# A change to a kernel

A Trainium2 kernel in raw Bass. Each change is traced through the code before it is run; then its result is given, and at the end why.

## The inputs

From the reference program:

~~~python
kernel_name = 'mk_xattn_ffn_d1_seqx_r4_10a197'
~~~

The reference program's inputs, by name, type and shape:

~~~text
x: float32 [16, 112, 256]
ctx_1024: float32 [16, 375, 256]
L0_xattn_w_sim: float32 [768]
L0_xattn_b_sim: float32 [1]
L0_xattn_W_qv: float32 [1024, 256]
L0_xattn_b_qv: float32 [256]
L0_ffn_ln1_w: float32 [4, 256]
L0_ffn_ln2_w: float32 [4, 256]
L0_ffn_wq: float32 [4, 256, 1024]
L0_ffn_wk: float32 [4, 256, 256]
L0_ffn_wv: float32 [4, 256, 256]
L0_ffn_wo: float32 [4, 1024, 256]
L0_ffn_wr: float32 [4, 256, 8]
L0_ffn_wg: float32 [4, 8, 256, 512]
L0_ffn_wu: float32 [4, 8, 256, 512]
L0_ffn_wd: float32 [4, 8, 512, 256]
~~~

## The kernel

This version passes the check below. Parts that the changes do not touch are left out, as marked.

~~~python
from contextlib import ExitStack
import concourse.bass as bass
from concourse import mybir
ALU = mybir.AluOpType
ACT = mybir.ActivationFunctionType
AX_X = mybir.AxisListType.X
F32 = mybir.dt.float32
BF16 = mybir.dt.bfloat16
U32 = mybir.dt.uint32
I32 = mybir.dt.int32
B, S, D = 16, 112, 256
CTX = 375
CR = 125
CB = CTX // CR
L, NH, NKV, HD = 4, 16, 4, 64
FF, E, TOPK = 512, 8, 2
KD = D // 128
GB = 4
GN = GB * S
# ... lines 20 to 24 left out
SLOT = 128
DECS = 5
PARTS = ((0, 9), (9, 16))
PN = max(z - a for a, z in PARTS)
WHOLE = -(-(PARTS[0][1] * S * TOPK - E * (SLOT - 1)) // SLOT)
NT = B * S * TOPK // SLOT + E - 1
TILES = ((NT + 1) // 2, NT // 2)
FIRST = PARTS[0][1] * S * TOPK // SLOT + E
NK = NT - E
MA = PARTS[0][1] * S // SLOT
MB = ((B - PARTS[0][1]) * S + SLOT - 1) // SLOT
HROWS = NT * SLOT
assert NT % 2 == 1 and WHOLE % 2 == 0
DX = D + 4
# ... lines 39 to 42 left out
C_ID, C_H = 0, 128
# ... lines 44 to 59 left out
def constants():
# ... lines 61 to 74 left out
    c[:, C_M:C_M + MA] = SLOT * (1 + np.arange(MA))
    c[:, C_T:C_T + NK] = np.arange(NK)
    c[:, C_G:C_G + E] = SLOT * (WHOLE + np.arange(E))
    c[:, C_TRI:C_END] = (np.arange(E)[None, :] <= np.arange(E)[:, None]).reshape(-1)
    for j in range(2):
        for part, n in ((0, 64), (1, S - 64)):
            row = 64 * part + np.arange(n)[:, None]
            c[64 * j:64 * j + n, C_ROWS + part * S:C_ROWS + part * S + S] = t[None, :] == row
            c[64 * j:64 * j + n, C_CAUSAL + part * S:C_CAUSAL + part * S + S] = np.where(t[None, :] < row, np.float32(NEG), np.float32(0))
    c[:, C_H:C_H + PN] = -0.5
    return c
class Steps:
    def __init__(self, engine, sem, base):
        self.engine, self.sem, self.base, self.n = engine, sem, base, 0
    def __call__(self, instruction):
        self.n += 1
        instruction.then_inc(self.sem, 1)
        self.engine.wait_ge(self.sem, self.base + self.n)
def xattn_ffn(nc, x, ctx_1024, w_sim, b_sim, W_qv, b_qv, ln1_w, ln2_w, wq, wk, wv, wo, wr, wg, wu, wd, const, out):
    with ExitStack() as stack:
        def sb(name, shape, dt=F32):
            return stack.enter_context(nc.sbuf_tensor(name, shape, dt))
        def sem(name):
            return stack.enter_context(nc.semaphore(name))
# ... lines 99 to 105 stand in the diff
        wd_s = arena[:, 16384:24576]
        at = [0]
        def part(width, p=128):
            at[0] += width
            assert at[0] <= 24576
# ... lines 111 to 136 left out
        y_in = sb("y_in", [S, 2, TOPK, D])
# ... lines 138 to 145 left out
        xe = [sb(f"xe{u}", [128, DX])[:, :] for u in range(2)]
        res_l = qk[0:S, 0:B * D].rearrange("p (b d) -> p b d", b=B)
        v_s = sb("v_s", [S, GB, NKV * HD])
        parena = sb("parena", [128, NH * S])
        prob = parena[0:S, :].rearrange("q (n k) -> q n k", n=NH)
        tarena = sb("tarena", [128, NKV * GN])
        probT = tarena[0:S, :].rearrange("k (n t) -> k n t", n=NKV)
        y_late = [arena[0:S, i * TOPK * D:(i + 1) * TOPK * D].rearrange("p (k d) -> p k d", k=TOPK) for i in range(B - PARTS[0][1])]
# ... lines 154 to 160 stand in the diff
        hidT = hidG[0].rearrange("p (c t) -> p c t", c=4)
        rope = [sb(f"rope{i}", [128, GN]) for i in range(2)]
# ... lines 163 to 165 left out
        ident = cst[:, C_ID:C_ID + 128]
# ... lines 167 to 179 left out
        route = sb("route", [S, (4 * PN * TOPK + 1) * E + PN * TOPK])
# ... lines 181 to 183 left out
        hot_all, jump_all, mask_all = (route_part(PN * TOPK * E) for _ in range(3))
        rank_all = route_part((PN * TOPK + 1) * E)
        idxf_all = route_part(PN * TOPK)
        oh_b = [sb(f"oh_b{h}", [S, (z - a) * TOPK + 2, E], BF16) for h, (a, z) in enumerate(PARTS)]
# ... lines 188 to 190 left out
        whole, over, first, jump = (sb(n, [S, E]) for n in ("whole", "over", "first", "jump"))
        posf = sb("posf", [S, PN * TOPK])
        posn = sb("posn", [S, PN * TOPK], U32)
        pos = sb("pos", [S, B, TOPK], U32)
        pos_x = sb("pos_x", [S, B, TOPK], U32)
        wts = sb("wts", [S, B, TOPK])
        tef = sb("tef", [1, NK - WHOLE, 2 * E])
        tes = sb("tes", [1, NK - WHOLE])
        tew = sb("tew", [1, NK - WHOLE])
# ... lines 200 to 210 left out
        ps = stack.enter_context(nc.psum_tensor("ps", [128, 8, 512], F32))
        ld_const, ld_const2, ld_xw, ld_ln = sem("ld_const"), sem("ld_const2"), sem("ld_xw"), sem("ld_ln")
        ld_dec = [sem(f"ld_dec{i}") for i in range(DECS)]
        ld_x = [sem(f"ld_x{i}") for i in range(4)]
        ld_wq = sem("ld_wq")
        ld_wo, ld_wv, ld_mw, ld_raw, aw_ready = (sem(n) for n in ("ld_wo", "ld_wv", "ld_mw", "ld_raw", "aw_ready"))
        ld_xe = [sem(f"ld_xe{i}") for i in range(2)]
# ... lines 218 to 223 stand in the diff
        scattered = [sem(f"scattered{i}") for i in range(2)]
        c_bf, z_ready = sem("c_bf"), sem("z_ready")
        enc_ready, xT_done, decT_ready, encT_ready, e3_ready = (sem(n) for n in ("enc_ready", "xT_done", "decT_ready", "encT_ready", "e3_ready"))
        sim_done, max_ready, exp_done, rec_ready, attn_ready, aT_done, aT_ready, hq_done, hq_ready = (sem(n) for n in (
            "sim_done", "max_ready", "exp_done", "rec_ready", "attn_ready", "aT_done", "aT_ready", "hq_done", "hq_ready"))
        bt_top, bt_exp, bt_row, bt_col, hc_ready, wm_ready = (sem(n) for n in (
            "bt_top", "bt_exp", "bt_row", "bt_col", "hc_ready", "wm_ready"))
        eh_ready, xb_ready, p_done, r_ready, x_ready = (sem(n) for n in ("eh_ready", "xb_ready", "p_done", "r_ready", "x_ready"))
        p_v, p_qk, p_sc, p_pt, p_ot, p_wo, p_t2, p_lg, p_t1, p_rt = (sem(n) for n in (
            "p_v", "p_qk", "p_sc", "p_pt", "p_ot", "p_wo", "p_t2", "p_lg", "p_t1", "p_rt"))
        a_v, a_exp, a_pt, a_ot, a_sq1, a_xn1, a_t1, a_sq2, a_t2, a_rt = (sem(n) for n in (
            "a_v", "a_exp", "a_pt", "a_ot", "a_sq1", "a_xn1", "a_t1", "a_sq2", "a_t2", "a_rt"))
        d_rope, d_max, d_norm, d_wo, d_lg, d_x, d_yr, d_oh, d_rt, d_pos, d_te, d_out, d_gate = (sem(n) for n in (
            "d_rope", "d_max", "d_norm", "d_wo", "d_lg", "d_x", "d_yr", "d_oh", "d_rt", "d_pos", "d_te", "d_out", "d_gate"))
        m_tx, m_g, m_u, m_th, m_dn, moe_done = (sem(n) for n in ("m_tx", "m_g", "m_u", "m_th", "m_dn", "moe_done"))
        m_xT, m_tanh, m_hT = (sem(n) for n in ("m_xT", "m_tanh", "m_hT"))
        m_r, m_h, m_y, m_z = (sem(n) for n in ("m_r", "m_h", "m_y", "m_z"))
        dv, dm, dx, passed = sem("dv"), sem("dm"), sem("dx"), sem("passed")
        g_eps, g_r1, g_r2, g_rope = (sem(n) for n in ("g_eps", "g_r1", "g_r2", "g_rope"))
        var_ready, factors_ready = ([sem(f"{n}{i}") for i in ("e", "o")] for n in ("var", "factors"))
        ZP = 112
        zero = tarena[0:ZP, 0:5 * DX].rearrange("p (r d) -> p r d", r=5)
        rows = ZP * 5
        ZERO_STORES = HROWS // rows
        assert HROWS % rows == 0
# ... lines 249 to 251 left out
        def alone(engine):
            engine.sem_inc(passed, 1)
# ... lines 254 to 259 left out
        def _(sp):
# ... lines 261 to 286 left out
            def layer_of(a, l):
                return a[l] if isinstance(l, int) else a[bass.ds(l, 1)].rearrange("a r c -> (a r) c")
# ... lines 289 to 295 left out
                quarter = layer_of(wo, l).rearrange("(p j i d) n -> j d p i n", p=2, j=2, i=4)[j]
                sp.dma_start(wo_s[64 * j:64 * j + 64, 4 * p:4 * p + 4, :], quarter[:, p]).then_inc(ld_wo, 16)
# ... lines 298 to 308 stand in the diff
            load_dec(7)
            load_dec(8)
# ... lines 311 to 322 left out
            def layer_io(l, last):
# ... lines 324 to 329 left out
                def load_tile(T, u, peeled=False):
                    if not peeled:
                        sp.wait_ge(m_r, l * NT + T - 1)
                        alone(sp)
                    sp.dma_start(xe[u], sorted_x[bass.ds((NT - 1) * SLOT - T * SLOT, SLOT), :]).then_inc(ld_xe[u], 16)
                def store_tile(T, u):
# ... lines 336 to 356 stand in the diff
                    sp.dma_start(out[gs].rearrange("b s d -> s b d"), x_sb[:, gs, 0:D]).then_inc(st_out, 16)
                def between(piece):
# ... lines 359 to 365 left out
                sp.wait_ge(scattered[0], (l + 1) * 16 * PARTS[0][1] * TOPK)
                load_tile(0, 0, True)
                load_tile(1, 1, True)
# ... lines 369 to 396 stand in the diff
                        store_rows(0)
                if last:
# ... lines 399 to 404 left out
        def _(pool):
            pool.memset(tarena[:, :], 0.0).then_inc(z_ready, 1)
# ... lines 407 to 411 left out
            assert ZERO_FROM >= 0
            eps = Steps(pool, g_eps, 0)
            def norm_factors(out, var, at=0):
                width = var.shape[-1]
                alone(pool)
# ... lines 417 to 432 left out
            def arrange_weights(n):
                pool.wait_ge(ld_raw, n * 16 * 2)
                alone(pool)
                for k in range(KD):
                    for h in range(2):
                        for a in range(2):
                            for p in range(2):
                                src = raw[:, k, 0:NH * HD].rearrange("x (p j i h a d) -> x p h a i j d", p=2, j=2, i=4, h=2, a=2)[:, p, h, a]
                                dst = wqk_s[:, k, 2 + 4 * p:6 + 4 * p, :].rearrange("x i (j a h d) -> x h a i j d", j=2, a=2, h=2)[:, h, a]
                                pool.tensor_copy(dst, src)
                            src = raw[:, k, NH * HD:(NH + NKV) * HD].rearrange("x (p j h a d) -> x h a p j d", p=2, j=2, h=2, a=2)[:, h, a]
                            dst = wqk_s[:, k, 0:2, :].rearrange("x p (j a h d) -> x h a p j d", j=2, a=2, h=2)[:, h, a]
                            last = pool.tensor_copy(dst, src)
                last.then_inc(aw_ready, 1)
            def gather(l, b):
                if b >= 2:
                    pool.wait_ge(d_yr, l * B + b - 1)
                alone(pool)
                for k in range(TOPK):
                    pool.indirect_dma_start(
                        out=y_in[:, b % 2, k, :], out_offset=None,
                        in_=sorted_y[0:FIRST * SLOT, :] if b < PARTS[0][1] else sorted_y,
                        in_offset=bass.IndirectOffsetOnAxis(ap=pos[:, b, k:k + 1], axis=0)).then_inc(gathered[b % 2], 16)
# ... lines 456 to 459 left out
            def out_factors(l, h):
                a, z = PARTS[h]
# ... lines 462 to 467 left out
            def stored(l, tiles):
                for u in range(2):
                    pool.wait_ge(st_ye[u], (l - 1) * 16 * TILES[u] + (tiles + 1 - u) // 2 * 16 + 16)
            SOONER = (3, 7)
            def attention(l):
                for b in range(B):
# ... lines 474 to 476 left out
                    if l and b + LEAD + 1 < B:
                        if b + LEAD + 1 == PARTS[0][1]:
# ... lines 479 to 487 left out
                    if b == PARTS[0][1]:
                        out_factors(l, 0)
            def scatter(h, b):
                for k in range(TOPK):
                    pool.indirect_dma_start(
                        out=sorted_x if h == 0 else sorted_x[0:HROWS - WHOLE * SLOT, :],
                        out_offset=bass.IndirectOffsetOnAxis(ap=pos_x[:, b, k:k + 1], axis=0),
                        in_=x_sb[:, b, :], in_offset=None).then_inc(scattered[h], 16)
            def scatter_first(l, a, z):
                if a == 0:
                    pool.wait_ge(d_pos, l * 2 + 1)
                    alone(pool)
                for b in range(a, z):
                    scatter(0, b)
            def move_rows(l):
                scatter_first(l, SOONER[1], PARTS[0][1])
                out_factors(l, 1)
                pool.wait_ge(d_pos, l * 2 + 2)
# ... lines 506 to 511 stand in the diff
                    gather(l, b)
                in_factors(l, 0)
# ... lines 514 to 519 left out
            for i in range(-4, B + 4):
# ... lines 521 to 536 left out
                if ZERO_FROM <= i < B:
                    n = i - ZERO_FROM
                    pool.dma_start(sorted_x[rows * n:rows * n + rows, :].rearrange("(r p) d -> p r d", p=ZP), zero).then_inc(st_zero, 16)
# ... lines 540 to 549 left out
            for b in range(PARTS[0][1]):
                gather(L, b)
            stored(L, NT)
            for b in range(PARTS[0][1], B):
                i = b - PARTS[0][1]
                for k in range(TOPK):
                    pool.indirect_dma_start(
                        out=y_late[i][:, k, :], out_offset=None, in_=sorted_y,
                        in_offset=bass.IndirectOffsetOnAxis(ap=pos[:, b, k:k + 1], axis=0)).then_inc(late[i], 16)
        @block.tensor
        def _(pe):
            pe.wait_ge(ld_const, 16)
            def turn(b):
                pe.wait_ge(ld_dec[b % DECS], (b // DECS + 1) * 16)
                for k in range(KD):
                    for c in range(CB):
                        last = pe.transpose(ps[:, k, c * CR:c * CR + CR],
                                            dec[b % DECS][:, c, :].rearrange("p (m k) -> p k m", k=KD)[:, k], ident[0:CR, 0:CR])
                    last.then_inc(xT_done, 1)
                pe.wait_ge(enc_ready, b + 1)
                for k in range(KD):
                    last = pe.transpose(ps[:, 2, k * S:k * S + S],
                                        enc[:, b, :].rearrange("p (m k) -> p k m", k=KD)[:, k], ident[0:S, 0:S])
# ... lines 573 to 581 left out
            def batt_rows(m):
                pe.wait_ge(max_ready, 4 * m + 4)
                return pe.transpose(ps[0:2, 4, BT_ROW:BT_ROW + S], simmax[:, 2 * m:2 * m + 2], ident[0:S, 0:S])
            def batt_columns(m):
# ... lines 586 to 588 left out
                return pe.transpose(ps[0:S, 4, BT_COL:BT_COL + 2], batt_row, ident[0:2, 0:2])
# ... lines 590 to 612 left out
            def project(b, half):
# ... lines 614 to 621 left out
                pieces = [(hqT[:, b % 4, k, :], wqv[:, 2 + k, :]) for k in range(KD)]
# ... lines 623 to 628 left out
            def norm_turn(l, g, k, bank, at):
                if k == 0:
                    pe.wait_ge(a_xn1, l * B + 2 * g + 2)
                for u in range(2):
                    last = pe.transpose(ps[:, bank, at + u * S:at + u * S + S],
                                        xn1[:, u, :].rearrange("p (m k) -> p k m", k=KD)[:, k], ident[0:S, 0:S])
# ... lines 635 to 666 left out
            def layer(l, last_layer):
                def turn_probs(b, unit):
# ... lines 669 to 673 left out
                    for i in range(4):
                        last = pe.transpose(ps[0:S, 4 + j, i * S:i * S + S], prob[:, p * 8 + j * 4 + i, :], ident[0:S, 0:S])
# ... lines 676 to 687 left out
                def turn_x(b):
                    pe.wait_ge(d_wo, l * B + b + 1)
                    for k in range(KD):
                        last = pe.transpose(ps[:, 7, k * S:k * S + S],
                                            x_sb[:, b, 0:D].rearrange("p (m k) -> p k m", k=KD)[:, k], ident[0:S, 0:S])
# ... lines 693 to 706 left out
                def count_rows(h, bank):
                    pe.wait_ge(d_oh, l * 2 + h + 1)
                    N = (PARTS[h][1] - PARTS[h][0]) * TOPK
# ... lines 710 to 713 left out
                        pe.matmul(ps[0:S, bank, RANKS + n * E:RANKS + out_w], ones_b[:, :], hot[:, E:E + out_w - n * E],
                                  start=False, stop=False)
# ... lines 716 to 722 stand in the diff
                        last = pe.transpose(ps[:, bank, k * SLOT:k * SLOT + SLOT],
                                            xe[u][:, 0:D].rearrange("p (m k) -> p k m", k=KD)[:, k], ident)
                    last.then_inc(m_tx, 1)
                def up(T, u, e, w, bank, done):
                    for k in range(KD):
# ... lines 728 to 750 stand in the diff
                    return pe.value_load(tile_e[0:1, bass.ds(T, 1)], min_val=0, max_val=E - 1)
                def early_turns(T):
                    n = l + 1
                    if T == AHEAD + 3:
# ... lines 755 to 757 left out
                    if T == AHEAD + 7:
                        norm_turn(n, 1, 0, 5, 256)
                    if T == AHEAD + 8:
                        pe.wait_ge(a_t1, n * B + 3)
                        norm_turn(n, 1, 1, 5, 256)
                def early_heads(T):
                    n, m = l + 1, T - AHEAD - 3
# ... lines 765 to 771 left out
                def iteration(b):
                    g, odd = b // 2, b % 2
                    more = g + 1 < NP
                    if b:
# ... lines 776 to 793 left out
                        if b == B - 1:
                            pe.wait_ge(ld_mw, (l + 1) * 16 * 3 * E)
                            pe.wait_ge(d_te, l * 2 + 1)
                            e0, e1 = expert_of(0), expert_of(1)
# ... lines 798 to 803 left out
                    else:
# ... lines 805 to 807 left out
                        elif more:
                            heads_of(l, g + 1, 2, 0)
                        else:
                            up(0, 0, e0, wg_s, 0, m_g)
# ... lines 812 to 820 left out
                    elif odd:
                        up(0, 0, e0, wu_s, 1, m_u)
# ... lines 823 to 829 left out
                    else:
                        pe.wait_ge(a_exp, l * 32 + 2 * b + 2)
                        if odd:
                            up(1, 1, e1, wg_s, 2, m_g)
# ... lines 834 to 847 left out
                def tile(T, u, n, first=False, early=False, end=False, count=False):
                    e = expert_of(T)
                    if not first:
# ... lines 851 to 856 stand in the diff
                    if early:
                        early_turns(T)
                    up(T, u, e, wu_s, 2 * u + 1, m_u)
                    if first:
                        turn_x(B - 1)
                    if not end:
                        turn_tile(T + 1, 1 - u, n)
                    if early:
                        early_heads(T)
# ... lines 866 to 880 stand in the diff
                tile(2, 0, 2, count=True)
                tile(3, 1, 3)
                for i in range(2, WHOLE // 2):
# ... lines 884 to 898 stand in the diff
                if i >= 3:
                    project(i - 3, 0)
# ... lines 901 to 942 left out
        def _(act):
# ... lines 944 to 957 left out
            def normalise(b, out):
                act.wait_ge(factors_ready[out], b + 1)
                src, dst, done = (res[:, b, :], x_sb[:, b, 0:D], x_ready) if out else (x_sb[:, b, 0:D], enc[:, b, :], enc_ready)
                act.activation(dst, src, ACT.Identity, bias=shift[out][:, b:b + 1], scale=rstd[out][:, b:b + 1]).then_inc(done, 1)
# ... lines 962 to 983 left out
            def square_in(l, b, first=False):
                if first:
# ... lines 986 to 997 left out
            def copy_in(l, g, k, bank, at, turned=2):
                act.wait_ge(p_t1, l * B + 2 * g + turned)
                if not isinstance(l, int):
                    alone(act)
                scale = ln1T[:, l, k:k + 1] if isinstance(l, int) else ln1T[:, bass.ds(l, 1), k]
# ... lines 1003 to 1015 left out
            def layer(l, last_layer):
# ... lines 1017 to 1028 left out
                def copy_out(b):
                    act.wait_ge(p_t2, l * B + b + 1)
                    alone(act)
                    for k in range(KD):
                        last = act.activation(x2T[:, k, :], ps[:, 7, k * S:k * S + S], ACT.Copy,
                                              scale=ln2T[:, bass.ds(l, 1), k])
                    last.then_inc(a_t2, 1)
                def gate_exponents(h):
                    act.wait_ge(d_gate, l * 2 + h + 1)
                    n = PARTS[h][1] - PARTS[h][0]
                    act.activation(gate[:, 1, 0:n], gate[:, 0, 0:n], ACT.Exp).then_inc(a_rt, 1)
                def copy_tile(T, u, bank=5):
                    act.wait_ge(m_tx, l * NT + T + 1)
                    alone(act)
                    for k in range(KD):
                        last = act.activation(xeT[u][:, k, :], ps[:, bank, k * SLOT:k * SLOT + SLOT], ACT.Copy,
                                              scale=ln2T[:, bass.ds(l, 1), k])
                    last.then_inc(m_xT, 1)
                def tanh(T, u):
                    act.wait_ge(m_g, l * NT + T + 1)
                    act.wait_ge(m_r, l * NT + T + 1)
# ... lines 1050 to 1058 stand in the diff
                    if b:
                        copy_outputs(b - 1, 0)
                        copy_outputs(b - 1, 1)
# ... lines 1062 to 1069 left out
                    else:
                        for u in range(2):
                            act.wait_ge(st_ye[u], l * 16 * TILES[u] + 16)
# ... lines 1073 to 1091 left out
                def early(T, place):
                    n, at = l + 1, T - AHEAD
# ... lines 1094 to 1113 left out
                            copy_in(n, 1, 1, 5, 256)
                def tile(T, u, first=False, ahead=False, end=False):
                    tanh(T, u)
# ... lines 1117 to 1122 stand in the diff
                        copy_tile(T + 1, 1 - u)
                    if ahead:
                        early(T, 1)
                for b in range(B):
# ... lines 1127 to 1144 stand in the diff
            act.dma_start(dec[0], ctx_1024[0].rearrange("(c p) d -> p c d", p=CR)).then_inc(ld_dec[0], 16)
            for i in range(-4, B):
# ... lines 1147 to 1154 left out
                if i >= 0:
# ... lines 1156 to 1158 left out
                    elif i:
# ... lines 1160 to 1198 left out
        def _(dve):
            step = Steps(dve, dx, 0)
            def spread_of(src, b, out):
                if b:
                    dve.wait_ge(var_ready[out], b)
                alone(dve)
                step(dve.bn_stats(stats[out], src))
                alone(dve)
# ... lines 1207 to 1260 left out
            def combine(step, l, b):
                rows = [y_in[:, b % 2, k, :] for k in range(TOPK)]
                if l == L and b >= PARTS[0][1]:
                    dve.wait_ge(late[b - PARTS[0][1]], 16 * TOPK)
                    rows = [y_late[b - PARTS[0][1]][:, k, :] for k in range(TOPK)]
                else:
                    dve.wait_ge(gathered[b % 2], (l - 1) * (16 * TOPK * B // 2) + (b // 2 + 1) * 16 * TOPK)
                row = x_sb[:, b, 0:D]
# ... lines 1269 to 1275 left out
            def rotate(step, l, g, m, bank, between=None):
# ... lines 1277 to 1287 left out
                dve.stream_shuffle(rope[m % 2][:, :], ps[:, bank, 0:GN], [(i + 16) % 32 for i in range(32)]).then_inc(step.sem, 1)
                step.n += 1
                dve.tensor_tensor(tokens(out_c), tokens(ps[:, bank, 0:GN]), bc(cst[:, C_COS:C_COS + S], 1, [128, GB, S]), ALU.mult)
                dve.wait_ge(step.sem, step.base + step.n)
                ins = dve.tensor_tensor(tokens(rope[m % 2][:, :]), tokens(rope[m % 2][:, :]),
                                        bc(cst[:, C_SIN:C_SIN + S], 1, [128, GB, S]), ALU.mult)
                if m == 0:
                    if between and g > 1:
                        ins.then_inc(step.sem, 1)
                        step.n += 1
                        between(2 * g - 3)
                        dve.wait_ge(step.sem, step.base + step.n)
# ... lines 1300 to 1308 left out
            def layer(l, last_layer):
# ... lines 1310 to 1363 left out
                def starts_of_first():
# ... lines 1365 to 1371 left out
                    dve.tensor_copy(tile_e[:, 0:WHOLE], tes[:, 0:WHOLE]).then_inc(d_te, 1)
# ... lines 1373 to 1415 left out
                def experts_of_later():
                    T = NK - WHOLE
                    step(dve.tensor_tensor(tef[:, :, :], bc(ends[0:1, :, :].rearrange("p a e -> p (a e)"), 1, [1, T, 2 * E]),
                                           bc(cst[0:1, C_T + WHOLE:C_T + NK], 2, [1, T, 2 * E]), ALU.is_le))
# ... lines 1420 to 1422 left out
                    dve.tensor_scalar(tile_e[:, WHOLE + E:NT], tes[:, :], float(E - 1), None, ALU.min).then_inc(d_te, 1)
                def places(h, rank):
                    b0, b1 = PARTS[h]
                    N = (b1 - b0) * TOPK
# ... lines 1427 to 1431 left out
                    step(dve.tensor_scalar(posn[:, 0:N], y, SLOT - 1, None, ALU.bitwise_and))
                    step(dve.tensor_scalar(posn[:, 0:N], posn[:, 0:N], 2.0, float((NT - 1) * SLOT), ALU.mult, ALU.add))
                    dve.tensor_tensor(x, posn[:, 0:N], y, ALU.subtract).then_inc(d_pos, 1)
                def gates(h):
                    b0, b1 = PARTS[h]
# ... lines 1437 to 1489 left out
                def copy_factors(T, u):
                    dve.wait_ge(m_tx, l * NT + T + 1)
                    dve.tensor_copy(er[:, u, :], xe[u][:, D + 1:D + 3]).then_inc(m_r, 1)
                def hidden(T, u):
# ... lines 1494 to 1496 left out
                    dve.wait_ge(m_u, l * NT + T + 1)
                    dve.scalar_tensor_tensor(out=hid, in0=th, scalar=er[:, u, 1:2], in1=ps[:, 2 * u + 1, :],
# ... lines 1499 to 1508 stand in the diff
                    dve.tensor_copy(ye[u], ps[:, 6, u * D:u * D + D]).then_inc(m_y, 1)
                def finish(b):
# ... lines 1511 to 1515 left out
                def early(T):
                    n, at = l + 1, T - AHEAD
                    if 3 <= at < 3 + LOADS:
                        rotate(step, n, 0, at - 3, 7)
                    if at < LEAD:
# ... lines 1521 to 1528 stand in the diff
                        choose(1)
# ... lines 1530 to 1536 stand in the diff
                    tile(i * 2 + 1, 1, i + 1)
                copy_factors(0, 0)
# ... lines 1539 to 1545 stand in the diff
                place_second()
                tile(3, 1, 2)
                tile(4, 0, 2)
# ... lines 1549 to 1556 stand in the diff
                    if last_layer and T > AHEAD:
                        finish(T - AHEAD - 1)
# ... lines 1559 to 1567 stand in the diff
                copy_result(NT - 1, 0, NT // 2 + 1)
                if last_layer:
                    for b in range(NT - 2 - AHEAD, B):
                        finish(b)
                else:
                    dve.wait_ge(m_y, (l + 1) * NT)
                    dve.sem_inc(moe_done, 1)
                    assert step.n == (DVE_LAYER if l else DVE_FIRST), step.n
            def startup():
                dve.wait_ge(ld_const2, 16)
                dve.wait_ge(z_ready, 4)
                dve.tensor_copy(tile_e[:, WHOLE:WHOLE + E], cst[0:1, C_E:C_E + E])
# ... lines 1580 to 1621 left out
            assert turns.n == DVE_LEAD
# ... lines 1623 to 1626 left out
BT_ROW, BT_COL, BT_HC = 3 * S, 4 * S, 4 * S + 2
X_PIECES = ((0, 1), (1, 4), (4, 8), (8, B))
# ... lines 1629 to 1635 stand in the diff
        "L0_ffn_wd"]
def kernel(**inputs):
# ... lines 1638 to 1645 left out
    for name, a in given.items():
        arrays[f"in_{name}_dram"] = a
        args.append(nc.dram_tensor(f"in_{name}_dram", a.shape, _mybir.dt.from_np(a.dtype), kind="ExternalInput").ap())
    args.append(nc.dram_tensor("out_0_dram", (B, S, D), _mybir.dt.float32, kind="ExternalOutput").ap())
# ... lines 1650 to 1652 left out
~~~

## The check

Each version is built for the chip and then run in the instruction-level simulator with its race detector on. The run must end, and the outputs must be finite and agree with the reference within bounds. A version can fail by a data race, a semaphore race, a deadlock, NaN or inf, wrong values, a read of memory that it has not written, or a refusal by the build. The simulator fills memory that was never written with NaN and refuses most reads of bytes that still belong to an earlier tile.

## Change 1, to the kernel above

~~~diff
--- before.py
+++ after.py
@@ -99,7 +99,7 @@
         sorted_x = nc.dram_tensor("sorted_x", [HROWS, DX], F32, kind="Internal").ap()
         sorted_y = nc.dram_tensor("sorted_y", [HROWS, D], F32, kind="Internal").ap()
         res_d = nc.dram_tensor("res_d", [S, B, D], F32, kind="Internal").ap()
-        hid_d = [nc.dram_tensor(f"hid_d{u}", [128, FF], F32, kind="Internal").ap() for u in range(2)]
+        hid_d = [nc.dram_tensor(f"hid_d{u}", [2, 128, 4, 64], F32, kind="Internal").ap() for u in range(2)]
         arena = sb("arena", [128, 3 * E * KD * FF])
         wg_s = arena[:, 0:8192]
         wu_s = arena[:, 8192:16384]
@@ -154,7 +154,7 @@
         xeT = [sb(f"xeT{u}", [128, KD, SLOT]) for u in range(2)]
         th = parena[:, 1024:1536]
         hid = parena[:, 512:1024]
-        hidB = tarena[:, 0:512]
+        hidB = [tarena[:, 0:512], parena[:, 0:512]]
         ye = [tarena[:, 1024 + 256 * u:1280 + 256 * u] for u in range(2)]
         oT = sb("oT", [128, 2, GN])
         hidG = [tarena[:, 512:1024], oT[:, :, :].rearrange("p a n -> p (a n)")[:, 0:512]]
@@ -218,6 +218,7 @@
         st_ye = [sem(f"st_ye{i}") for i in range(2)]
         st_hid = [sem(f"st_hid{i}") for i in range(2)]
         ld_hid = [sem(f"ld_hid{i}") for i in range(2)]
+        ld_late = [sem(f"ld_late{i}") for i in range(2)]
         st_res, st_zero, st_out, ld_res = sem("st_res"), sem("st_zero"), sem("st_out"), sem("ld_res")
         gathered = [sem(f"gathered{i}") for i in range(2)]
         late = [sem(f"late{b}") for b in range(PARTS[0][1], B)]
@@ -298,11 +299,11 @@
             def expert_weights(l):
                 for e in range(E):
                     sp.wait_ge(p_wo, l * B + e + 1)
-                    for w, s, k in ((wg, wg_s, KD), (wu, wu_s, KD), (wd, wd_s, 4)):
-                        src = w[l] if isinstance(l, int) else w[bass.ds(l, 1)].rearrange("a e r c -> (a e) r c")
-                        src = src.rearrange("e (p k) n -> p e k n", k=k)
-                        sp.dma_start(s[:, 1024 * e:1024 * e + 1024].rearrange("p (k n) -> p k n", k=k),
-                                     src[:, e]).then_inc(ld_mw, 16)
+                    for w, s in ((wg, wg_s), (wu, wu_s)):
+                        sp.dma_start(s[:, 1024 * e:1024 * e + 1024].rearrange("p (k n) -> p k n", k=KD),
+                                     w[l].rearrange("e (p k) n -> p e k n", k=KD)[:, e]).then_inc(ld_mw, 16)
+                    sp.dma_start(wd_s[:, 1024 * e:1024 * e + 1024].rearrange("p (h x) -> p h x", h=2),
+                                 wd[l].rearrange("e (h p w) n -> p e h (w n)", h=2, w=2)[:, e]).then_inc(ld_mw, 16)
             load_dec(5)
             load_dec(6)
             raw_weights(0)
@@ -336,21 +337,24 @@
                     sp.wait_ge(m_y, l * NT + T + 1)
                     sp.dma_start(sorted_y[bass.ds(T * SLOT, SLOT), :], ye[u]).then_inc(st_ye[u], 16)
                 def store_hidden(T, u, n):
-                    sp.wait_ge(m_z, l * (NT - 1) + T + 1)
+                    sp.wait_ge(m_z, l * 2 * HID + T - EARLY + 1)
                     alone(sp)
-                    if not (isinstance(T, int) and T < 2):
-                        sp.wait_ge(ld_hid[u], l * HID[u] * 64 + n * 64)
+                    if not (isinstance(T, int) and T < EARLY + 2):
+                        sp.wait_ge(ld_hid[u], l * HID * 16 + n * 16)
                         alone(sp)
-                    sp.dma_start(hid_d[u], hidB).then_inc(st_hid[u], 16)
+                    for r in range(4):
+                        sp.dma_start(hid_d[u][:, :, r, :].rearrange("h (c i) x -> i (h c) x", c=4),
+                                      hidB[u][32 * r:32 * r + 32, :].rearrange("i (g x) -> i g x", g=8)).then_inc(st_hid[u], 16)
                 def load_hidden(T, u, n):
-                    sp.wait_ge(st_hid[u], l * HID[u] * 16 + n * 16 + 16)
+                    sp.wait_ge(st_hid[u], l * HID * 64 + n * 64 + 64)
                     alone(sp)
-                    if not (isinstance(T, int) and T < 2):
+                    if isinstance(T, int) and T < EARLY + 2:
+                        sp.wait_ge(m_dn, l * NT + EARLY)
+                    else:
                         sp.wait_ge(m_dn, l * NT + T - 1)
-                        alone(sp)
-                    for c in range(4):
-                        sp.dma_start(hidG[u][32 * c:32 * c + 32, :].rearrange("i (r x) -> i r x", r=4),
-                                     hid_d[u][:, c * 128:c * 128 + 128].rearrange("(r i) x -> i r x", r=4)).then_inc(ld_hid[u], 16)
+                    alone(sp)
+                    sp.dma_start(hidG[u].rearrange("p (h x) -> p h x", h=2),
+                                  hid_d[u].rearrange("h p r x -> p h (r x)")).then_inc(ld_hid[u], 16)
                 def store_rows(g):
                     gs = slice(*OUT_PIECES[g])
                     sp.wait_ge(d_out, gs.stop)
@@ -369,28 +373,30 @@
                 if not last:
                     sp.wait_ge(p_v, l * NP + NP)
                     value_weights(l + 1)
-                def pair(i, first=False, pieces=False):
+                def pair(i, first=False, pieces=False, load=True, blocks=False):
                     for u in range(2):
-                        load_tile(i * 2 + u + 2, u)
+                        if load:
+                            load_tile(i * 2 + u + 2, u)
                         if pieces:
                             between(i * 2 + u)
-                        store_hidden(i * 2 + u, u, i)
+                        if blocks:
+                            store_hidden(i * 2 + u, u, i - EARLY // 2)
                         if not first:
                             store_tile(i * 2 + u - 2, u)
-                        load_hidden(i * 2 + u, u, i)
+                        if blocks:
+                            load_hidden(i * 2 + u, u, i - EARLY // 2)
                 pair(0, first=True, pieces=True)
                 pair(1, pieces=True)
                 for i in range(2, WHOLE // 2 - 1):
                     pair(i)
-                sp.wait_ge(scattered[1], (l + 1) * 16 * (B - PARTS[0][1]) * TOPK)
-                alone(sp)
-                with sp.Fori(WHOLE // 2 - 1, NT // 2 - 1) as i:
-                    pair(i)
+                pair(WHOLE // 2 - 1, load=False, blocks=True)
+                with sp.Fori(WHOLE // 2, NT // 2 - 1) as i:
+                    pair(i, blocks=True)
                 load_tile(NT - 1, 0)
                 for T in range(NT - 3, NT - 1):
-                    store_hidden(T, T % 2, T // 2)
+                    store_hidden(T, T % 2, T // 2 - EARLY // 2)
                     store_tile(T - 2, T % 2)
-                    load_hidden(T, T % 2, T // 2)
+                    load_hidden(T, T % 2, T // 2 - EARLY // 2)
                 for T in range(NT - 3, NT):
                     store_tile(T, T % 2)
                     if last and T == NT - 3:
@@ -506,6 +512,11 @@
                 alone(pool)
                 for b in range(*PARTS[1]):
                     scatter(1, b)
+                pool.wait_ge(scattered[1], (l + 1) * 16 * (B - PARTS[0][1]) * TOPK)
+                for u in range(2):
+                    pool.wait_ge(m_r, l * NT + WHOLE + u - 1)
+                    row = (NT - 1 - WHOLE - u) * SLOT
+                    pool.dma_start(xe[u], sorted_x[row:row + SLOT, :]).then_inc(ld_late[u], 16)
             def ahead(l):
                 stored(l, FIRST)
                 for b in range(4):
@@ -716,7 +727,11 @@
                     pe.matmul(ps[0:S, bank, RANKS:RANKS + out_w], low_b[:, :], hot[:, E:E + out_w], start=False, stop=True).then_inc(p_rt, 1)
                 wr_l = wr_s[:, bass.ds(l, 1), :, :].rearrange("p a k e -> p (a k) e")
                 def turn_tile(T, u, n, bank=5):
-                    pe.wait_ge(ld_xe[u], l * 16 * TILES[u] + n * 16)
+                    if isinstance(T, int) and WHOLE <= T < WHOLE + 2:
+                        pe.wait_ge(ld_late[u], (l + 1) * 16)
+                    else:
+                        late_one = 0 if isinstance(T, int) and T < WHOLE else 1
+                        pe.wait_ge(ld_xe[u], (l * (TILES[u] - 1) - late_one) * 16 + n * 16)
                     if not (isinstance(T, int) and T < 2):
                         pe.wait_ge(m_xT, l * NT + T)
                     for k in range(KD):
@@ -728,23 +743,27 @@
                         last = pe.matmul(ps[:, bank, :], xeT[u][:, k, :], w[:, bass.ds(e * 1024 + k * 512, 512)],
                                          start=(k == 0), stop=(k == KD - 1))
                     last.then_inc(done, 1)
-                def turn_last():
-                    pe.wait_ge(m_h, l * NT + NT)
+                def turn_hidden(T):
+                    n = l * (EARLY + 1) + min(T, EARLY)
+                    pe.wait_ge(m_h, l * NT + T + 1)
+                    if T:
+                        pe.wait_ge(m_hT, n)
                     for c in range(4):
                         last = pe.transpose(ps[:, 4, c * SLOT:c * SLOT + SLOT],
-                                            hid.rearrange("p (m c) -> p c m", c=4)[:, c], ident)
+                                            hid.rearrange("p (h m w) -> p h w m", h=2, w=2)[:, c // 2, c % 2], ident)
                     last.then_inc(m_th, 1)
                 def down(T, u, n, e):
-                    if isinstance(T, int) and T == NT - 1:
-                        pe.wait_ge(m_hT, l + 1)
+                    if n is None:
+                        pe.wait_ge(m_hT, l * (EARLY + 1) + min(T, EARLY) + 1)
                         rows = hidT
                     else:
-                        pe.wait_ge(ld_hid[u], l * HID[u] * 64 + n * 64)
-                        rows = hidG[u].rearrange("p (t c) -> p c t", c=4)
+                        pe.wait_ge(ld_hid[u], l * HID * 16 + n * 16)
+                        rows = hidG[u].rearrange("p (h t w) -> p h w t", h=2, w=2)
                     if not (isinstance(T, int) and T == 0):
                         pe.wait_ge(m_y, l * NT + T)
                     for c in range(4):
-                        last = pe.matmul(ps[:, 6, u * D:u * D + D], rows[:, c], wd_s[:, bass.ds(e * 1024 + c * D, D)],
+                        chunk = rows[:, c, :] if n is None else rows[:, c // 2, c % 2, :]
+                        last = pe.matmul(ps[:, 6, u * D:u * D + D], chunk, wd_s[:, bass.ds(e * 1024 + c * D, D)],
                                          start=(c == 0), stop=(c == 3))
                     last.then_inc(m_dn, 1)
                 def expert_of(T):
@@ -851,6 +870,8 @@
                         pe.wait_ge(m_xT, l * NT + T + 1)
                         pe.wait_ge(m_h, l * NT + T - 1)
                         up(T, u, e, wg_s, 2 * u, m_g)
+                        if isinstance(T, int) and T <= EARLY:
+                            turn_hidden(T - 1)
                     if count:
                         pe.wait_ge(d_lg, (l + 1) * B)
                         count_rows(1, 7)
@@ -866,15 +887,18 @@
                     if early and end:
                         pe.wait_ge(m_h, l * NT + NT - 1)
                         scores(l + 1, 0, 0)
+                    if isinstance(T, int) and T <= EARLY:
+                        down(T - 1, 1 - u, None, expert_of(T - 1))
+                    elif not (isinstance(T, int) and T == EARLY + 1):
+                        down(T - 2, u, n - 1 - u - EARLY // 2, expert_of(T - 2))
                     if first:
                         route_logits(B - 1)
-                    else:
-                        down(T - 2, u, n - 1 - u, expert_of(T - 2))
                 def pair(i):
                     tile(i * 2, 0, i + 1)
                     tile(i * 2 + 1, 1, i + 2)
                 for b in range(B):
                     iteration(b)
+                turn_hidden(0)
                 for p in range(2):
                     out_project(B - 1, p)
                 tile(1, 1, 2, first=True)
@@ -884,15 +908,16 @@
                     pair(i)
                 pe.wait_ge(d_te, l * 2 + 2)
                 alone(pe)
-                with pe.Fori(WHOLE // 2, AHEAD // 2) as i:
+                pair(WHOLE // 2)
+                with pe.Fori(WHOLE // 2 + 1, AHEAD // 2) as i:
                     pair(i)
                 for T in range(AHEAD, NT):
                     tile(T, T % 2, (T + 1) // 2 + 1, early=not last_layer, end=(T == NT - 1))
-                down(NT - 2, 1, NT // 2, expert_of(NT - 2))
-                turn_last()
+                down(NT - 2, 1, HID, expert_of(NT - 2))
+                turn_hidden(NT - 1)
                 if not last_layer:
                     scores(l + 1, 0, 1)
-                down(NT - 1, 0, 0, expert_of(NT - 1))
+                down(NT - 1, 0, None, expert_of(NT - 1))
             for i in range(-2, B):
                 if i + 1 >= 0 and i + 1 < B:
                     similar(i + 1)
@@ -1050,9 +1075,10 @@
                     if not (isinstance(T, int) and T == 0):
                         act.wait_ge(m_h, l * NT + T)
                     act.activation(th, ps[:, 2 * u, :], ACT.Tanh, scale=er[:, u, 0:1]).then_inc(m_tanh, 1)
-                def copy_last():
-                    act.wait_ge(m_th, l + 1)
-                    act.wait_ge(m_dn, l * NT + NT - 2)
+                def copy_hidden(T):
+                    act.wait_ge(m_th, l * (EARLY + 1) + min(T, EARLY) + 1)
+                    if T:
+                        act.wait_ge(m_dn, l * NT + (T if T < EARLY else T - 1))
                     act.activation(hidT, ps[:, 4, :].rearrange("p (c t) -> p c t", c=4), ACT.Copy).then_inc(m_hT, 1)
                 def iteration(b):
                     g, odd = b // 2, b % 2
@@ -1117,6 +1143,8 @@
                     if first:
                         copy_out(B - 1)
                         square_out(B - 1)
+                    elif isinstance(T, int) and T <= EARLY:
+                        copy_hidden(T - 1)
                     if ahead:
                         early(T, 0)
                     if not end:
@@ -1127,18 +1155,22 @@
                     iteration(b)
                 copy_outputs(B - 1, 0)
                 copy_outputs(B - 1, 1)
+                copy_hidden(0)
                 tile(1, 1, first=True)
                 tile(2, 0)
                 tile(3, 1)
                 gate_exponents(1)
-                with act.Fori(2, AHEAD // 2) as i:
+                for T in range(4, EARLY + 2):
+                    tile(T, T % 2)
+                with act.Fori(EARLY // 2 + 1, AHEAD // 2) as i:
                     tile(i * 2, 0)
                     tile(i * 2 + 1, 1)
                 for T in range(AHEAD, NT):
                     tile(T, T % 2, ahead=not last_layer, end=(T == NT - 1))
                 if not last_layer:
+                    act.wait_ge(st_hid[1], (l + 1) * HID * 64)
                     exponents(l + 1, 0, 0, 0, 2)
-                copy_last()
+                copy_hidden(NT - 1)
                 if not last_layer:
                     exponents(l + 1, 0, 0, 2, 8)
                     exponents(l + 1, 0, 1)
@@ -1499,10 +1531,10 @@
                                              op0=ALU.mult, op1=ALU.mult).then_inc(m_h, 1)
                 def blocks(T, u, n):
                     dve.wait_ge(m_h, l * NT + T + 1)
-                    if not (isinstance(T, int) and T == 0):
-                        dve.wait_ge(st_hid[1 - u], l * HID[1 - u] * 16 + n * 16)
-                    dve.transpose(hidB.rearrange("p (c j k) -> p c k j", c=4, k=4),
-                                  hid.rearrange("p (c i k) -> p c k i", c=4, k=4)).then_inc(m_z, 1)
+                    if not (isinstance(T, int) and T < EARLY + 2):
+                        dve.wait_ge(st_hid[u], l * HID * 64 + n * 64)
+                    dve.transpose(hidB[u].rearrange("p (g j w) -> p g w j", g=8, w=2),
+                                  hid.rearrange("p (g i w) -> p g w i", g=8, w=2)).then_inc(m_z, 1)
                 def copy_result(T, u, n):
                     dve.wait_ge(m_dn, l * NT + T + 1)
                     dve.wait_ge(st_ye[u], l * 16 * TILES[u] + n * 16)
@@ -1521,8 +1553,9 @@
                         rows_in(step, n, at)
                 def tile(T, u, n, first=False, count=False):
                     hidden(T, u)
-                    blocks(T, u, n)
                     copy_factors(T + 1, 1 - u)
+                    if not (isinstance(T, int) and T < EARLY):
+                        blocks(T, u, n - u - EARLY // 2)
                     if first:
                         take_logits(B - 1)
                         top_two(B - 1)
@@ -1530,7 +1563,9 @@
                     if count:
                         copy_ranks(1, 7)
                         tiles_of_second()
-                    if not first:
+                    if isinstance(T, int) and T <= EARLY:
+                        copy_result(T - 1, 1 - u, n)
+                    elif not (isinstance(T, int) and T == EARLY + 1):
                         copy_result(T - 2, u, n - u)
                 def pair(i):
                     tile(i * 2, 0, i)
@@ -1539,7 +1574,6 @@
                 hidden(0, 0)
                 copy_factors(1, 1)
                 add_attention(B - 1)
-                blocks(0, 0, 0)
                 tile(1, 1, 1, first=True)
                 factors(1)
                 tile(2, 0, 1, count=True)
@@ -1549,8 +1583,10 @@
                 experts_of_later()
                 tile(5, 1, 3)
                 gates(1)
+                for T in range(6, EARLY + 2):
+                    tile(T, T % 2, T // 2 + T % 2)
                 alone(dve)
-                with dve.Fori(3, AHEAD // 2) as i:
+                with dve.Fori(EARLY // 2 + 1, AHEAD // 2) as i:
                     pair(i)
                 for T in range(AHEAD, NT - 1):
                     tile(T, T % 2, T // 2 + T % 2)
@@ -1559,9 +1595,9 @@
                     if not last_layer:
                         early(T)
                 hidden(NT - 1, 0)
+                copy_result(NT - 3, 0, NT // 2)
                 if not last_layer:
                     maxima(step, l + 1, 0, 0)
-                copy_result(NT - 3, 0, NT // 2)
                 copy_result(NT - 2, 1, NT // 2)
                 if not last_layer:
                     maxima(step, l + 1, 0, 1)
@@ -1629,7 +1665,9 @@
 HEAD_STEP = B - LOADS
 RANK_STEP = PARTS[0][1] + 1
 AHEAD = NT - 9
-HID = (NT // 2, NT // 2)
+EARLY = 6
+HID = (NT - 1 - EARLY) // 2
+assert EARLY % 2 == 0 and EARLY + 2 == WHOLE
 assert AHEAD > FIRST and AHEAD % 2 == 0
 _INS = ["x", "ctx_1024", "L0_xattn_w_sim", "L0_xattn_b_sim", "L0_xattn_W_qv", "L0_xattn_b_qv", "L0_ffn_ln1_w",
         "L0_ffn_ln2_w", "L0_ffn_wq", "L0_ffn_wk", "L0_ffn_wv", "L0_ffn_wo", "L0_ffn_wr", "L0_ffn_wg", "L0_ffn_wu",
~~~

### Trace

1. Hunks in order.
- `hid_d` becomes `[2,128,4,64]`.
- `hidB` becomes a pair, the second being `parena[:, 0:512]`.
- `ld_late` is added.
- `expert_weights` indexes `w[l]` and lays `wd_s` out by (h, w).
- `store_hidden` uses 4 DMAs, `load_hidden` uses one.
- SP `pair` gains `load` and `blocks`; the SP wait on `scattered[1]` goes.
- Pool loads tiles 8 and 9.
- PE changes `turn_tile`, `turn_hidden`, `down` and tile order.
- ACT gets `copy_hidden` and a wait on `st_hid[1]`.
- DVE changes `blocks` and the order of `copy_result`.
- `EARLY = 6`, and `HID` becomes a number.

2. Constants. 16*112*2 = 3584 rows make 28 tiles, so NT = 35 and TILES = (18, 17). WHOLE = ceil((2016-1016)/128) = 8, FIRST = 23, AHEAD = 26, HID = (35-1-6)/2 = 14. Both EARLY asserts hold. The block path serves tiles 6..33, 14 per parity. Tiles 0..5 and 34 use the PE transpose, 7 per layer.

3. Does the data layout agree? The DVE transpose gives `hidB[32r+a, 64g+2b+w] = hid[32r+b, 64g+2a+w]`. The store puts g = 4h+c at row 32c+i of half h, so `hid_d[h, p, r, (b w)] = hid[32r+b, 256h+2p+w]`. The load keeps h, then t = 32r+b, then w. `down` takes chunk c = 2h+w. `wd_s` column 1024e+512h+256w+n holds wd row 256h+2p+w, which is `e*1024 + c*D`. `turn_hidden` takes `(h m w)` at c//2, c%2, the same features. In the store, h steps 32768 and c steps 8192, so `(h c)` merges. SBUF dim 0 is the partition in each DMA. The layout closes.

4. Block counts. `m_z` rises 28 per layer and SP waits `l*28+T-5`. DVE `blocks` n: tile 8 has 4-0-3 = 1, tile 9 has 5-1-3 = 1, so each waits for 64 per previous store of its own buffer. `load_hidden` waits `n*64+64`: T=6 gives 64, T=8 gives 128, T=33 gives 896. Can increments of two stores mix? SP waits for the complete count before the load, and the next store waits on `ld_hid`, so each threshold is the full total. PE: tile 8 has n=5, 5-1-0-3 = 1; tile 9 has 6-1-1-3 = 1; tile 33 has 13; tile 34 has 14; the final down(33) has 14. All agree.

5. `hidT` is `hidG[0]`. `copy_hidden(T)` waits `m_dn` >= T, so down(T-1) has finished reading. The load for T=6 waits `m_dn` >= 6, all six early downs. For T=34 ACT waits 33, so down(32) is past. `hidG[1]` lies on `oT`; its first load waits six downs, after `out_project(B-1)` in the PE queue.

6. Single `hid`: can DVE overwrite it before the PE transpose reads it? `hidden(T)` waits `m_u` of T, and `turn_hidden(T-1)` stands before `up(T,u,e,wu_s,...)` in PE order; `turn_hidden(0)` precedes tile 1. PE matmuls complete in order, as the Trainium skill's TensorE page says. Closed.

7. Bank 4. `turn_hidden(T)` waits T copies, and T=34 waits 6; `m_hT` counts 7 per layer. T=0 has no such wait, but the last turned probabilities must be copied to `probT` before the attention matmuls. The banks of attention output and `out_project` are in lines left out. `copy_outputs(B-1, ...)` stands before `copy_hidden(0)` on ACT, so `probT` is read out before tarena 512:1024 is written.

8. Bank 6. down(0) moves into tile 1, before `route_logits(B-1)`. `turn_x(B-1)` waits `d_wo` first, so the attention sum has been read whatever its bank. Logits seem to sit in bank 7, since `count_rows(1, 7)` waits `d_lg`. Each `down(T)` waits `m_y` >= T. DVE copies tile 0 in tile 1, tile 5 in tile 6, none in tile 7, tile 6 in tile 8, as PE computes them. The `st_ye` arguments run 1,1,2,2,3,3 for tiles 0..5 and 4 for tile 6, the old values.

9. Cycle in the early tiles? PE tile T: gate, `turn_hidden(T-1)`, up, turn, then down(T-1) waiting `m_hT`. ACT: tanh(T), then `copy_hidden(T-1)`, whose needs (`m_th`, down(T-2)) come earlier on PE. tanh(T) needs hidden(T-1), earlier on DVE. At tile 1, down(0) needs only `copy_hidden(0)`, which precedes tanh(1) on ACT. No cycle.

10. The removed `scattered[1]` wait. SP's pair(3) loads nothing; pool waits `scattered[1]` fully, then loads tiles 8 and 9 after `m_r` >= 7 and 8, when tiles 6 and 7 are out of `xe`. SP `load_tile(10)` waits `m_r` >= 9, which needs `copy_factors(8)`, then `m_tx` for tile 8, then PE's `ld_late[0]`. The scatter is therefore ordered before it. Does `ld_xe` count? PE at tile 10: (17l-1)*16+6*16 is five loads in the layer (0,2,4,6,10). Right. Before tile 8 nothing is subtracted. PE unrolls pair(3) and pair(4), so `turn_tile` for 8 and 9 sees Python integers.

11. Could pool's `m_r` wait close a cycle? It needs `copy_factors(7)` in DVE tile 6, fed by SP loads of 6 and 7 in pair(2), which need nothing from this pool step. `d_pos` comes from `place_second` near tile 3. No cycle.

12. `hidB[1]` over `prob`. The first write is at T=7, long after turned probabilities. At the layer's end `exponents(l+1,0,0,0,2)` writes columns 0:224 while the store of tile 33 may read. The new `act.wait_ge(st_hid[1], (l + 1) * HID * 64)` closes that. It needs SP's store(33), which needs load(32) with `m_dn` >= 31 and `m_y` >= 31, both from tile 32; ACT has issued tile 34 by then. For `hidB[0]`, the load waits the store and down waits the load, so PE reaches the next layer's probabilities after it. The scratch of ACT's early squares is left out; columns 1536:1792 are free for 256 values.

13. End of layer on DVE: `copy_result(NT-3)` now precedes the maxima. It waits down(32), in PE tile 34, which needs `m_y` 32 (copied in DVE tile 33) and the load of 32. It closes.

14. `w[l]`: with a loop register for l the old code used `bass.ds`. The call of `expert_weights` is left out, so whether l is an integer there is not shown. `ld_mw` still gets 3 per expert.

15. No fault stands in the printed lines. The riskiest new access is the `exponents` write over `hidB[1]`, closed by the `st_hid[1]` wait; next is SP's tile 10 load, closed through `ld_late`. The residual doubt is the register index `w[l]` and the unseen banks. A pass is forecast.

Verdict before the run: it passes the check (chance of passing: 80 in 100).

### Result

The version passed the check. It also gave the right result on a Trainium2 chip.

## Why change 1 passed

A near version failed with a data race:

~~~text
RaceCondition: Single-core race (core 0)
WRITE(parena) without proper synchronization with prior op READ(parena) that updates st_hid1 to 848, but this WRITE only waited on st_hid1 >= 832. The prior op is SDMA packets on HWDGE queue of SP (qSPDynamicHW) engines 0,1,2,3,4,5,6,7,8,9,10,11,12,13,14,15 (#270 on engine 0).
Prior Instruction I-326 :  SP DMACopy out=[dt.float32@hid_d1_set:[[256, 32], [8192, 8], [1, 64]]] in=[dt.float32@parena_set:[[1792, 32], [64, 8], [1, 64]]] queue=qSPDynamicHW mode=Copy oob_is_err=True cce_op=AluOpType.bypass single_packet=False ant_dge_precooked=True  update:S[st_hid1]+=16
[cut]
~~~

From that version to this one:

~~~diff
--- before.py
+++ after.py
@@ -1169,4 +1169,5 @@
                     tile(T, T % 2, ahead=not last_layer, end=(T == NT - 1))
                 if not last_layer:
+                    act.wait_ge(st_hid[1], (l + 1) * HID * 64)
                     exponents(l + 1, 0, 0, 0, 2)
                 copy_hidden(NT - 1)
~~~

The risky place is the end of a layer. The change puts `hidB[1]` on `parena[:, 0:512]`, memory that also holds `prob`. The last odd block store, T = 33, is four SP DMAs reading those columns. Meanwhile ACT goes on to `exponents(l + 1, 0, 0, 0, 2)`, where `prob` heads 0 and 1 would be columns 0:224. ACT's earlier waits do not cover that store. The line `act.wait_ge(st_hid[1], (l + 1) * HID * 64)` does: HID = 14 and each store adds 4 × 16 = 64, so layer 0 waits for 896.

The near version lacks only this line. Its message names a parena read by the SP DMA with source `[[1792, 32], [64, 8], [1, 64]]`, which is a `store_hidden` quarter. That DMA raises `st_hid1` to 848 = 13 × 64 + 16, so it is the first of the four DMAs of the fourteenth store. The write had waited only for 832, thirteen stores. The writer is cut from the message; it is likely the `exponents` call after the added wait.

The deciding rule, from the message and the code: a compute engine's write over a DMA's source must be ordered after that DMA's completion, here by a wait on its full completion count. The DMA page agrees that only the full count shows the DMA is done. `hidB[0]` is ordered through its load and `down`.

The trace in hindsight. The forecast was right. Step 12 decided it: it named `hidB[1]` over `prob`, columns 0:224, the store of tile 33 and the `st_hid[1]` wait. Step 4's 14 blocks per parity give the 896 that the wait needs, and the near version's 848 against 832 fits that count. Step 7 rested on left-out bank lines, step 8 on a guess about the logits' bank, step 12 on left-out scratch columns, and step 14 on the unseen call of `expert_weights`. The passing run settles that `w[l]` builds there and that no bank conflict was reported. The correct chip run is a separate result and agrees.

To carry over. When a DMA source buffer is moved onto memory that the next layer reuses, check that the first engine to overwrite it waits, directly or through a chain of waits, for the last store's full semaphore count, all of its split DMAs included.
